# Transformer decoder layer: causal self-attention, masked cross-attention, gated feed-forward

A Trainium2 kernel in raw Bass, and a series of changes to it. Each change is traced through the code, then its result is given.

The kernel software-pipelines batches: one phase runs the self-attention of batch `b` (parts "a"), the cross-attention and feed-forward of batch `rb = b - 1` (parts "r") and the first projections of batch `b + 1` (parts "n"). `SEQUENCE` gives the tensor, Activation and vector engines the same order of fills of three rotating PSUM banks. The tensor engine raises `gen_full` per fill, and a reader releases a bank through `gen_read`. The Activation engine does copies, exponentials and tanh, the vector engine does reductions, normalisation and residual sums, and Pool computes `rstd` for the four norms and the low halves of several operands, among them `H_s`. Semaphores with a fixed count per batch order most of the rest: a `Signal` between engines, a `Chain` for dependent instructions of one engine.

## The inputs

The reference program's inputs, by name, type and shape:

~~~text
x: float32 [32, 256, 256]
ctx_1024: float32 [32, 77, 256]
mask_BxS2xS_ik0: int32 [32, 77, 256]
L0_attn_W_Q: float32 [256, 16, 64]
L0_attn_W_K: float32 [256, 8, 64]
L0_attn_W_V: float32 [256, 8, 64]
L0_attn_W_out: float32 [64, 16, 256]
L0_attn_b_out: float32 [256]
L0_xattn_ln_w: float32 [256]
L0_xattn_ln_b: float32 [256]
L0_xattn_Wq: float32 [256, 512]
L0_xattn_Wkv: float32 [256, 1024]
L0_xattn_Wout: float32 [512, 256]
L0_ffn_w_gate: int32 [768, 256]
L0_ffn_w_up: int32 [768, 256]
L0_ffn_w_down: int32 [256, 768]
~~~

## The kernel

This version passes the check below. Parts that the changes do not touch are left out, as marked.

~~~python
from contextlib import ExitStack
import concourse.bass as bass
from concourse import mybir
F32 = mybir.dt.float32
F32R = mybir.dt.float32r
I32 = mybir.dt.int32
ALU = mybir.AluOpType
ACT = mybir.ActivationFunctionType
AX_X = mybir.AxisListType.X
P = 128
EPS = 1e-5
NEG = -1e30
PAD_BIAS = -10000.0
TOP = 5
QUANT = 1.0 / 127.0
class Signal:
    def __init__(self, nc, ctx, name, per_batch, unit=1):
        self.sem = ctx.enter_context(nc.semaphore(name))
        self.per_batch = per_batch
        self.unit = unit
    def at(self, batch, count):
        value = (batch * self.per_batch + count) * self.unit
        return max(value, 0) if isinstance(value, int) else value
class Chain:
    def __init__(self, nc, ctx, name, per_batch):
        self.sem = ctx.enter_context(nc.semaphore(name))
        self.per_batch = per_batch
        self.n = 0
    def begin(self):
        self.n = 0
    def next(self):
        self.n += 1
        return self.sem
    def so_far(self, batch):
        return batch * self.per_batch + self.n
    def end(self):
        assert self.n == self.per_batch, (self.n, self.per_batch)
T_LAG, P_LAG = 2, 3
SEQUENCE = [
    ["S", "rXK", "rT10", "rT11"],
    ["S", "aQ2", "rXV"],
    ["T", "S", "rXQ0", "rXQ1"],
    ["T", "S", "rSIM00", "rSIM01", "P", "aQ3"],
    ["T", "S", "rSIM10", "rSIM11", "P"],
    ["T", "S", "rT200", "rT201", "P"],
    ["T", "S", "rXPV0", "rT210", "rT211", "P"],
    ["T", "S", "rXPV1", "P", "nQ0"],
    ["T", "nK0", "rXOUT", "P", "nQ1"],
    ["T", "nK1", "rT30", "rT31", "P", "rFFN0", "rFFN1"],
    ["P", "rFFN2", "rFFN3", "nV0", "rDOWN0", "rFFN4", "rFFN5", "aOUT", "nV1", "rDOWN1"],
]
BANKS = 3
class Phase:
    def __init__(self, b, parts, turn):
        self.b, self.rb, self.turn = b, b - 1, turn
        self.attn, self.rest, self.next = "a" in parts, "r" in parts, "n" in parts
        names = [n for step in SEQUENCE for n in step if n[0] in parts]
        assert len(names) % BANKS == 0
        self.turns = len(names) // BANKS
        self.index = {n: i for i, n in enumerate(names)}
    def step(self, i):
        pair = {"S": i, "T": i - T_LAG, "P": i - P_LAG}
        return [(n, pair.get(n)) for n in SEQUENCE[i] if n in self.index or (n in pair and self.attn)]
    def bank(self, name):
        return self.index[name] % BANKS
    def full(self, name):
        return self.turn * BANKS + self.index[name] + 1
    def read(self, *names, before=None):
        counts = {}
        for name in names + (before,) * (before is not None):
            turns = self.index[name] // BANKS + (name != before)
            counts[self.bank(name)] = max(turns, counts.get(self.bank(name), 0))
        return [(bank, self.turn + turns) for bank, turns in counts.items()]
def decoder_layer(nc, x, xT, ctxT, maskT, wq, wk, wv, wo, b_out, ln_w, ln_b, xwq, xwkv, xwo, wg, wu, wd, out):
    B, S, D = x.shape
    V = ctxT.shape[2]
    KD = D // P
    T = S // P
    HE = wq.shape[1]
    KE = wk.shape[1]
    E = 64
    NP = HE // P
    NJ = KE // P
    XE = xwq.shape[1]
    XP = XE // P
    XH = XE // E
    HID = wg.shape[1]
    KH = HID // P
    SCALE = E ** -0.5
    NORMS = 4
    PAIR = T * S + T * P
    def phases(eng, body):
        start = Phase(-1, "n", 0)
        first = Phase(0, "an", start.turns)
        full = Phase(1, "arn", start.turns + first.turns)
        last = Phase(B - 1, "ar", full.turn + (B - 2) * full.turns)
        end = Phase(B, "r", last.turn + last.turns)
        body(start)
        body(first)
        with eng.Fori(1, B - 1) as b:
            body(Phase(b, "arn", b * full.turns + (full.turn - full.turns)))
        body(last)
        body(end)
    with ExitStack() as ctx:
        def sb(name, shape, dt=F32):
            return ctx.enter_context(nc.sbuf_tensor(name, shape, dt))
        def signal(name, per_batch, unit=1):
            return Signal(nc, ctx, name, per_batch, unit)
        def halves(name, shape):
            return sb(name + "_hi", shape, F32R), sb(name + "_lo", shape, F32R)
# ... lines 111 to 119 left out
        wu_s = halves("wu", [P, KD, HID])
        wd_s = halves("wd", [P, KH, D])
        lnw = sb("lnw", [P, KD])
        lnb = sb("lnb", [P, KD])
# ... lines 124 to 132 left out
        QT = sb("QT", [P, 2, 2, S])
        KB = sb("KB", [P, NJ, 2, S])
        Vt = sb("Vt", [P, T, KE])
        SM = sb("SM", [P, 2, PAIR])
        least = sb("least", [P, 2, 4])
        total = sb("total", [P, 2, 4])
        PT = sb("PT", [P, 2, PAIR])
        Z_s = halves("Z", [P, NP, S])
        X = sb("X", [P, T, D])
        XN = sb("XN", [P, T * D])
        XN_t = XN[:, :].rearrange("p (t d) -> p t d", t=T)
        Y = sb("Y", [P, T, D])
# ... lines 145 to 156 left out
        KX = sb("KX", [P, XP, 2 * V])
        VX = sb("VX", [P, XE])
        SX = sb("SX", [P, XH, V])
        PX = sb("PX", [P, XH, P])
        pmax = sb("pmax", [P, 3, XH])
        den = sb("den", [P, 2, XH])
        QX = sb("QX", [P, XH * P])
        QX_q = QX[:, :].rearrange("p (c s) -> p c s", c=XP)
        QX_p = QX[:, :].rearrange("p (h s) -> p h s", h=XH)
        G = sb("G", [P, 2, S])
        H_s = halves("H", [P, KH // 2, S])
        ZX_s = [z[:, NP - XP:NP, :] for z in Z_s]
        stage = [PX[:, :, :].rearrange("p h s -> p (h s)"), QX[:, :]]
        def bank(name):
            return ctx.enter_context(nc.psum_tensor(name, [P, 512], F32))
# ... lines 172 to 185 left out
        gen_full = ctx.enter_context(nc.semaphore("gen_full"))
        gen_read = [ctx.enter_context(nc.semaphore(f"gen_read{i}")) for i in range(BANKS)]
# ... lines 188 to 200 left out
        xn_ready = signal("xn_ready", 1)
        moments_a = signal("moments_a", 2)
        rstd_a = signal("rstd_a", 2)
        dve_a = Chain(nc, ctx, "dve_a", NP + 3)
        pool_a = Chain(nc, ctx, "pool_a", 2)
        moments_r = signal("moments_r", 2)
        rstd_r = signal("rstd_r", 2)
# ... lines 208 to 216 left out
        x2_ready = signal("x2_ready", 1)
        tanh_done = signal("tanh_done", KH)
        h_high = signal("h_high", KH)
        h_low = signal("h_low", KH)
        out_ready = signal("out_ready", 1)
        waited = ctx.enter_context(nc.semaphore("waited"))
# ... lines 223 to 230 left out
        def stage_of(n):
            _, _, per, cols = weights[n]
            flat = stage[n % 2][:, 0:per * cols].rearrange("p (k n) -> p k n", k=per)
            return flat if weights[n][0].dtype == F32 else flat.bitcast(I32)
        EARLY = 4
# ... lines 236 to 238 left out
        SETS = 10
        def halves_view(t):
            return t.rearrange("p (c s) -> p c s", c=2)
        block = ctx.enter_context(nc.Block())
        @block.sync
        def _(sp):
            def load_xT(b):
                sp.wait_ge(xT_high.sem, xT_high.at(b, 0))
                sp.wait_ge(xT_low.sem, xT_low.at(b, 0))
                sp.dma_start(xT_in[:, :, :], xT[b].rearrange("(k p) s -> p k s", p=P)).then_inc(xT_loaded.sem, 16)
            def load_x(b):
                sp.wait_ge(moments_a.sem, moments_a.at(b, -1))
                sp.dma_start(x_in[:, :, :], x[b].rearrange("(t p) d -> p t d", p=P)).then_inc(x_loaded.sem, 16)
            def load_ctx(b):
                if not isinstance(b, int) or b > 0:
                    sp.wait_ge(s_full.sem, s_full.at(b, 5))
                sp.dma_start(ctx_in[:, :, 0:V], ctxT[b].rearrange("(k p) v -> p k v", p=P)).then_inc(ctx_loaded.sem, 16)
                sp.wait_ge(mask_read.sem, mask_read.at(b, 0))
                sp.dma_start(mask_in[:, :, :], maskT[b].rearrange("(t p) v -> p t v", p=P)).then_inc(mask_loaded.sem, 16)
            def store(b):
                sp.wait_ge(out_ready.sem, out_ready.at(b, 1))
                sp.dma_start(out[b].rearrange("(t p) d -> p t d", p=P), Y[:, :, :]).then_inc(y_free.sem, 16)
# ... lines 261 to 286 left out
        def _(pe):
            def split_product(o, left, right, first=True, last=True):
                pe.matmul(o, left[0], right[0], start=first, stop=False)
                pe.matmul(o, left[0], right[1], start=False, stop=False)
                return pe.matmul(o, left[1], right[0], start=False, stop=last)
            def project(o, left, right, k_tiles):
                for k in range(k_tiles):
                    ins = split_product(o, left(k), right(k), k == 0, k == k_tiles - 1)
                return ins
            def tile_of(parts, cols):
                return lambda k: [part[:, k, cols] for part in parts]
            def body(ph):
                b, rb = ph.b, ph.rb
                whole = slice(None)
                def inputs_of(name):
                    kind, last = name[1:], name[-1]
                    if kind[:3] == "SIM":
                        return f"rXQ{last}", "rXK"
                    if kind[:3] == "XPV":
                        return "rXV", f"rT2{last}0", f"rT2{last}1"
                    if kind == "XOUT":
                        return "rXPV0", "rXPV1"
                    if kind[:3] == "FFN":
                        return "rT30", "rT31"
                    return ()
                def fill(name):
                    for bank, value in ph.read(*inputs_of(name), before=name):
                        pe.wait_ge(gen_read[bank], value)
                    ps = gen[ph.bank(name)]
                    two = halves_view(ps[:, :])
# ... lines 317 to 374 left out
                    elif kind[:4] == "DOWN":
                        half = KH // 2
                        pe.wait_ge(h_low.sem, h_low.at(rb, half * (c + 1)))
                        for t in range(T):
# ... lines 379 to 381 left out
                def scores(i):
                    q = QT[:, i // 2 % 2, i % 2, :]
                    if i >= NP // 2:
                        for bank, value in ph.read(f"aQ{i // 2}"):
                            pe.wait_ge(gen_read[bank], value)
                    for t in range(T):
                        keys = P * (t + 1)
                        pe.wait_ge(s_masked.sem, s_masked.at(b, 2 * i + t - 1))
                        pe.matmul(s_ps[t][:, 0:2 * keys], q[:, t * P:(t + 1) * P], KB[:, i // 2, :, 0:keys],
                                  start=True, stop=True).then_inc(s_full.sem, 1)
# ... lines 392 to 405 left out
                def values(i):
# ... lines 407 to 418 left out
                    ins.then_inc(z_full.sem, 1)
                if ph.attn and not ph.rest:
                    for bank in range(BANKS):
                        pe.wait_ge(gen_read[bank], ph.turn)
                for i in range(len(SEQUENCE)):
                    for name, pair in ph.step(i):
# ... lines 425 to 430 left out
                        else:
                            if name == "nQ0":
                                pe.wait_ge(xT_high.sem, xT_high.at(b + 1, 1))
                                pe.wait_ge(xT_low.sem, xT_low.at(b + 1, 1))
                            if not ph.attn and ph.next:
                                pe.wait_ge(w_low.sem, {"Q": 2, "K": 3, "V": 4}[name[1]])
                            if not ph.rest and name == "aOUT":
                                pe.wait_ge(w_low.sem, len(weights))
                                pe.wait_ge(small_in.sem, 16 * 4)
# ... lines 440 to 444 left out
        def _(act):
            def copy(o, i):
                return act.activation(o, i, ACT.Copy)
            def split_weight(n):
                act.wait_ge(staged[n % 2].sem, staged[n % 2].at(0, n // 2 + 1))
                copy(weights[n][1][0], stage_of(n)).then_inc(w_high.sem, 1)
            def body(ph):
                b, rb = ph.b, ph.rb
                def gated_high(m):
                    for bank, value in ph.read(f"rFFN{m}"):
                        act.wait_ge(gen_read[bank], value)
                    if m == KH // 2:
                        act.wait_ge(gen_full, ph.full("rDOWN0"))
                    copy(H_s[0][:, m % (KH // 2), :], G[:, m % 2, :]).then_inc(h_high.sem, 1)
                def fill(name):
                    ps = gen[ph.bank(name)]
                    read_out = gen_read[ph.bank(name)]
                    kind, c = name[1:], int(name[-1]) if name[-1].isdigit() else 0
                    if kind[:4] == "DOWN":
                        gated_high(KH // 2 * (c + 1) - 1)
                    if kind[0] == "V" or kind in ("OUT", "XV", "XOUT") or kind[:3] == "SIM" or kind[:4] == "DOWN":
                        return
                    act.wait_ge(gen_full, ph.full(name))
                    if kind[0] == "Q":
                        copy(QT[:, c % 2, :, :], halves_view(ps[:, :])).then_inc(read_out, 1)
                    elif kind[0] == "K":
                        for h in range(2):
                            rows = slice(h * E, (h + 1) * E)
                            ins = copy(KB[rows, 2 * c:2 * c + 2, h, :], halves_view(ps[rows, :]))
                        ins.then_inc(read_out, 1)
                    elif kind[:2] == "T1":
                        act.wait_ge(gen_full, ph.full("rT11"))
                        act.activation(XN[:, c * S:(c + 1) * S], ps[:, 0:S], ACT.Identity, scale=lnw[:, c:c + 1],
                                       bias=lnb[:, c:c + 1]).then_inc(read_out, 1)
                        if c == 1:
                            for bank, value in ph.read("rT10", "rT11"):
                                act.wait_ge(gen_read[bank], value)
                            copy(NT_s[0][:, :, :], halves_view(XN[:, :])).then_inc(nt_high.sem, 1)
                    elif kind == "XK":
                        for h in range(2):
                            rows = slice(h * E, (h + 1) * E)
                            ins = copy(KX[rows, :, h * V:(h + 1) * V],
                                       ps[rows, :].rearrange("p (m v) -> p m v", m=XP)[:, :, 0:V])
                        ins.then_inc(read_out, 1)
                    elif kind[:2] == "XQ":
                        copy(QX_q[:, 2 * c:2 * c + 2, :], halves_view(ps[:, :])).then_inc(read_out, 1)
                    elif kind[:2] == "T2":
                        copy(QX_p[:, 4 * c:4 * c + 4, :], ps[:, :].rearrange("p (h s) -> p h s", h=4))\
                            .then_inc(read_out, 1)
                    elif kind[:3] == "XPV":
                        copy(ZX_s[0][:, :, c * P:(c + 1) * P], ps[:, :].rearrange("p (m s) -> p m s", m=XP))\
                            .then_inc(zx_high.sem, 1)
                    elif kind[:2] == "T3":
                        copy(NT_s[0][:, c, :], ps[:, 0:S]).then_inc(nt_high.sem, 1)
                    elif kind[:3] == "FFN":
                        if c >= 2:
                            act.wait_ge(h_low.sem, h_low.at(rb, c - 1))
                        act.activation(G[:, c % 2, :], ps[:, 0:S], ACT.Tanh, scale=0.5 * QUANT)\
                            .then_inc(tanh_done.sem, 1)
                        if c % (KH // 2) > 0:
                            gated_high(c - 1)
                def exps(i):
                    act.wait_ge(s_masked.sem, s_masked.at(b, 2 * i + 2))
                    sm = SM[:, i % 2, :]
                    for n, (at, keys) in enumerate(((0, P), (P, P), (2 * P, S), (2 * P + S, S))):
                        part = sm[:, at:at + keys]
                        ins = act.activation(part, part, ACT.Exp, scale=-1.0, bias=least[:, i % 2, n:n + 1],
                                             accum_out=total[:, i % 2, n:n + 1])
                    ins.then_inc(exp_done.sem, 1)
                def context_exps(t):
                    act.wait_ge(sx_shifted.sem, sx_shifted.at(rb, t + 1))
                    act.activation(SX[:, :, :], SX[:, :, :], ACT.Exp)
                    act.activation(pmax[:, 2, :], pmax[:, 1, :], ACT.Exp).then_inc(sx_exp.sem, 1)
                def split_x():
                    act.wait_ge(xT_loaded.sem, xT_loaded.at(b + 1, 1))
                    copy(xT_s[0][:, :, :], xT_in[:, :, :]).then_inc(xT_high.sem, 1)
                if ph.next and not ph.attn:
                    split_x()
                if ph.rest:
                    act.wait_ge(ctx_loaded.sem, ctx_loaded.at(rb, 1))
                    copy(ctx_s[0][:, :, :], ctx_in[:, :, :]).then_inc(ctx_high.sem, 1)
                for i in range(len(SEQUENCE)):
                    for name, pair in ph.step(i):
# ... lines 528 to 537 left out
                        else:
                            fill(name)
                            if name in ("rSIM01", "rSIM11"):
                                context_exps(int(name[4]))
                    if ph.next and ph.attn and i == 5:
                        split_x()
                    if ph.attn and not ph.rest:
                        for n in late_weights[i]:
                            split_weight(n)
# ... lines 547 to 552 left out
        def _(dve):
            def split_weight(n):
                dve.wait_ge(w_high.sem, w_high.at(0, n + 1))
                high, low = weights[n][1]
                dve.tensor_tensor(low, stage_of(n), high.bitcast(F32), ALU.subtract).then_inc(w_low.sem, 1)
            def stand_alone():
                dve.sem_inc(waited, 1)
            def body(ph):
# ... lines 561 to 563 left out
                def moments_of(src, k, chain, batch, ready):
                    for t in range(T):
                        ins = dve.bn_stats(stats[:, k, t, :], src[:, t, :])
                    ins.then_inc(chain.next(), 1)
                    dve.wait_ge(chain.sem, chain.so_far(batch))
                    stand_alone()
                    for t in range(T):
                        ins = dve.bn_aggr(moments[:, k, t, :], stats[:, k, t, :])
                    ins.then_inc(ready.sem, 1)
                def normed(dst, src, k):
                    for t in range(T):
                        ins = dve.tensor_scalar(dst[:, t, :], src[:, t, :], moments[:, k, t, 0:1],
                                                rstd[:, k, t:t + 1], ALU.subtract, ALU.mult)
                    return ins
# ... lines 578 to 583 left out
                                                     ALU.mult, ALU.add)
                    ins.then_inc(dve_r.next(), 1)
                    dve.wait_ge(dve_r.sem, dve_r.so_far(rb))
                    found = taken[:, :, V - 1]
                    dve.tensor_scalar(count[:, :, 0], found, -1.0, float(TOP), ALU.mult, ALU.add)
                    dve.tensor_scalar(count[:, :, 1], found, float(TOP), NEG, ALU.is_ge, ALU.mult).then_inc(dve_r.next(), 1)
                    dve.wait_ge(dve_r.sem, dve_r.so_far(rb))
                    dve.tensor_scalar(count[:, :, 0], count[:, :, 0], 0.0, None, ALU.max)
                    dve.tensor_scalar(pad_bias[:, :], count[:, :, 1], PAD_BIAS, None, ALU.add)
                    dve.scalar_tensor_tensor(out=taken[:, :, :], in0=taken[:, :, :], scalar=float(TOP),
                                                        in1=allowed[:, :, :], op0=ALU.is_le, op1=ALU.mult).then_inc(dve_r.next(), 1)
                    dve.wait_ge(dve_r.sem, dve_r.so_far(rb))
                    dve.tensor_scalar(taken[:, :, :], taken[:, :, :], -1.0, -NEG, ALU.add, ALU.mult)\
                        .then_inc(mask_read.sem, 1)
                def context_shift(t):
                    for bank, value in ph.read(f"rSIM{t}0", f"rSIM{t}1"):
                        dve.wait_ge(gen_read[bank], value)
                    dve.tensor_reduce(pmax[:, 0, :], SX[:, :, :], AX_X, ALU.max).then_inc(dve_r.next(), 1)
                    dve.wait_ge(dve_r.sem, dve_r.so_far(rb))
                    dve.tensor_scalar(pmax[:, 0, :], pmax[:, 0, :], pad_bias[:, t:t + 1], None, ALU.max).then_inc(dve_r.next(), 1)
                    dve.wait_ge(dve_r.sem, dve_r.so_far(rb))
                    dve.tensor_scalar(pmax[:, 1, :], pmax[:, 0, :], -1.0, pad_bias[:, t:t + 1], ALU.mult, ALU.add)
                    dve.tensor_tensor(SX[:, :, :], SX[:, :, :], pmax[:, 0, :].unsqueeze(2).broadcast_to([P, XH, V]),
                                      ALU.subtract).then_inc(sx_shifted.sem, 1)
                def context_probs(t):
                    dve.wait_ge(sx_exp.sem, sx_exp.at(rb, t + 1))
                    dve.tensor_reduce(den[:, 0, :], SX[:, :, :], AX_X, ALU.add).then_inc(dve_r.next(), 1)
                    dve.wait_ge(dve_r.sem, dve_r.so_far(rb))
                    dve.scalar_tensor_tensor(out=den[:, 1, :], in0=pmax[:, 2, :], scalar=count[:, t, 0:1],
                                                        in1=den[:, 0, :], op0=ALU.mult, op1=ALU.add).then_inc(dve_r.next(), 1)
                    dve.wait_ge(dve_r.sem, dve_r.so_far(rb))
                    dve.reciprocal(den[:, 0, :], den[:, 1, :]).then_inc(dve_r.next(), 1)
                    dve.wait_ge(dve_r.sem, dve_r.so_far(rb))
                    if t > 0:
                        dve.wait_ge(gen_full, ph.full(f"rT2{t - 1}1"))
                    dve.tensor_tensor(PX[:, :, 0:V], SX[:, :, :], den[:, 0, :].unsqueeze(2).broadcast_to([P, XH, V]),
                                      ALU.mult).then_inc(px_ready.sem, 1)
                def fill(name):
                    ps = gen[ph.bank(name)]
                    two = halves_view(ps[:, :])
                    read_out = gen_read[ph.bank(name)]
                    kind, c = name[1:], int(name[-1]) if name[-1].isdigit() else 0
                    if kind[0] == "V":
                        dve.wait_ge(gen_full, ph.full(name))
                        dve.tensor_copy(Vt[:, c, :], ps[:, :]).then_inc(read_out, 1)
                    elif kind == "OUT":
                        dve.wait_ge(x_biased.sem, x_biased.at(b, 1))
                        dve.wait_ge(gen_full, ph.full(name))
                        dve.tensor_tensor(X[:, :, :], two, x_in[:, :, :], ALU.add).then_inc(read_out, 1)
                    elif kind == "T11":
                        dve.wait_ge(nt_high.sem, nt_high.at(rb, 1))
                        dve.tensor_tensor(NT_s[1][:, :, :], halves_view(XN[:, :]), NT_s[0][:, :, :].bitcast(F32),
                                          ALU.subtract).then_inc(nt_low.sem, 1)
                    elif kind == "XV":
                        dve.wait_ge(gen_full, ph.full(name))
                        dve.tensor_copy(VX[:, :], ps[:, :]).then_inc(read_out, 1)
                    elif kind[:3] == "SIM":
                        t = int(kind[3])
                        if name == "rSIM00":
                            dve.wait_ge(mask_read.sem, mask_read.at(rb, 1))
                        if t > 0:
                            dve.wait_ge(px_ready.sem, px_ready.at(rb, t))
                        dve.wait_ge(gen_full, ph.full(name))
                        dve.scalar_tensor_tensor(out=SX[:, 4 * c:4 * c + 4, :],
                                                 in0=ps[:, 0:4 * V].rearrange("p (h v) -> p h v", h=4), scalar=SCALE,
                                                 in1=taken[:, t, :].unsqueeze(1).broadcast_to([P, 4, V]),
                                                 op0=ALU.mult, op1=ALU.add).then_inc(read_out, 1)
                    elif kind[:3] == "XPV":
                        dve.wait_ge(zx_high.sem, zx_high.at(rb, c + 1))
                        cols = slice(c * P, (c + 1) * P)
                        dve.tensor_tensor(ZX_s[1][:, :, cols], ps[:, :].rearrange("p (m s) -> p m s", m=XP),
                                          ZX_s[0][:, :, cols].bitcast(F32), ALU.subtract).then_inc(read_out, 1)
                    elif kind == "XOUT":
                        dve.wait_ge(gen_full, ph.full(name))
                        dve.tensor_tensor(X[:, :, :], two, X[:, :, :], ALU.add).then_inc(read_out, 1)
                        for bank, value in ph.read(name):
                            dve.wait_ge(gen_read[bank], value)
                        moments_of(X, 2, dve_r, rb, moments_r)
                        dve.wait_ge(rstd_r.sem, rstd_r.at(rb, 1))
                        normed(X, X, 2).then_inc(x2_ready.sem, 1)
                    elif kind[:2] == "T3":
                        dve.wait_ge(nt_high.sem, nt_high.at(rb, 2 + c))
                        dve.tensor_tensor(NT_s[1][:, c, :], ps[:, 0:S], NT_s[0][:, c, :].bitcast(F32),
                                          ALU.subtract).then_inc(read_out, 1)
                    elif kind[:3] == "FFN":
                        dve.wait_ge(tanh_done.sem, tanh_done.at(rb, c + 1))
                        g = G[:, c % 2, :]
                        dve.scalar_tensor_tensor(out=g, in0=g, scalar=1.0, in1=ps[:, 0:S],
                                                            op0=ALU.add, op1=ALU.mult).then_inc(dve_r.next(), 1)
                        dve.wait_ge(dve_r.sem, dve_r.so_far(rb))
                        dve.tensor_tensor(g, ps[:, S:2 * S], g, ALU.mult).then_inc(read_out, 1)
                    elif kind == "DOWN0":
                        dve.wait_ge(y_free.sem, y_free.at(rb, 1))
                        dve.wait_ge(gen_full, ph.full(name))
                        dve.scalar_tensor_tensor(out=Y[:, :, :], in0=two, scalar=0.5 * QUANT ** 3, in1=X[:, :, :],
# ... lines 679 to 685 left out
                    for t in range(T):
                        keys = P * (t + 1)
                        dve.wait_ge(s_full.sem, s_full.at(b, 2 * i + t + 1))
                        stand_alone()
                        for h in range(2):
                            at = 2 * P * t + h * keys
                            ins = dve.tensor_tensor_reduce(SM[:, i % 2, at:at + keys],
                                                           s_ps[t][:, h * keys:(h + 1) * keys],
                                                           causal[:, S - keys:S], -SCALE, -3 * NEG, ALU.add, ALU.min,
                                                           least[:, i % 2, 2 * t + h:2 * t + h + 1])
                        ins.then_inc(s_masked.sem, 1)
                def first_normed():
                    dve.wait_ge(rstd_a.sem, rstd_a.at(b, 1))
                    normed(X, X, 0).then_inc(dve_a.next(), 1)
                    dve.wait_ge(dve_a.sem, dve_a.so_far(b))
                    moments_of(X, 1, dve_a, b, moments_a)
                def normalised(i):
                    dve.wait_ge(exp_done.sem, exp_done.at(b, i + 1))
                    dve.reciprocal(total[:, i % 2, :], total[:, i % 2, :]).then_inc(dve_a.next(), 1)
                    dve.wait_ge(dve_a.sem, dve_a.so_far(b))
                    for n, (at, keys) in enumerate(((0, P), (P, P), (2 * P, S), (2 * P + S, S))):
                        part = SM[:, i % 2, at:at + keys]
                        ins = dve.tensor_scalar(part, part, total[:, i % 2, n:n + 1], None, ALU.mult)
                    ins.then_inc(p_ready.sem, 1)
                for i in range(len(SEQUENCE)):
                    if ph.attn and 1 <= i <= NP:
                        normalised(i - 1)
                    for name, pair in ph.step(i):
                        if name == "T":
                            dve.wait_ge(pt_full.sem, pt_full.at(b, 2 * pair + 2))
                            dve.wait_ge(z_full.sem, z_full.at(b, pair - 1))
                            dve.tensor_copy(PT[:, pair % 2, 2 * S:PAIR], pt_ps[1][:, 0:2 * P])\
                                .then_inc(pt1_ready.sem, 1)
                        elif name == "S":
                            masked(pair)
                        elif name == "P":
                            if pair % 2:
                                dve.wait_ge(z_high.sem, z_high.at(b, (pair + 1) // 2))
                                dve.tensor_tensor(Z_s[1][:, pair - 1:pair + 1, :], halves_view(z_ps[:, :]),
                                                  Z_s[0][:, pair - 1:pair + 1, :].bitcast(F32),
                                                  ALU.subtract).then_inc(z_low.sem, 1)
                        else:
                            if name == "rT10":
                                dve.wait_ge(rstd_a.sem, rstd_a.at(rb, 2))
                                normed(XN_t, X, 1).then_inc(xn_ready.sem, 1)
                            if name == "rSIM10":
                                context_probs(0)
                            if name == "rDOWN1" and ph.attn:
                                first_normed()
                            fill(name)
                            if name in ("rSIM01", "rSIM11"):
                                context_shift(int(name[4]))
                            if name == "aOUT":
                                for bank, value in ph.read(name):
                                    dve.wait_ge(gen_read[bank], value)
                                moments_of(X, 0, dve_a, b, moments_a)
                    if ph.rest and i == 2:
                        masks()
                    if ph.rest and i == 5:
                        context_probs(1)
                    if ph.attn and not ph.rest:
                        for n in late_weights[i]:
                            split_weight(n)
                if ph.attn and not ph.rest:
                    first_normed()
                if ph.attn:
                    dve_a.end()
                if ph.rest:
                    for bank, value in ph.read("rDOWN1"):
                        dve.wait_ge(gen_read[bank], value)
                    moments_of(Y, 3, dve_r, rb, moments_r)
                if ph.rest:
                    dve.wait_ge(rstd_r.sem, rstd_r.at(rb, 2))
                    normed(Y, Y, 3).then_inc(out_ready.sem, 1)
                    dve_r.end()
                if ph.attn and not ph.rest:
                    dve.wait_ge(pool_set.sem, SETS + 1)
            for n in range(EARLY):
                split_weight(n)
            dve.wait_ge(pool_set.sem, pool_set.at(0, SETS))
            phases(dve, body)
        @block.gpsimd
        def _(pool):
            def body(ph):
                b, rb = ph.b, ph.rb
                pool_a.begin()
                pool_r.begin()
                def inverse_deviation(k, chain, batch, moments_ready, rstd_ready, count):
                    pool.wait_ge(moments_ready.sem, moments_ready.at(batch, count))
                    pool.tensor_tensor(var[:, k, :], moments[:, k, :, 1], eps[:, :], ALU.add)\
                        .then_inc(chain.next(), 1)
                    pool.wait_ge(chain.sem, chain.so_far(batch))
                    pool.tensor_tensor(rstd[:, k, :], var[:, k, :], minus_half[:, :], ALU.pow)\
                        .then_inc(rstd_ready.sem, 1)
                if ph.rest:
                    pool.wait_ge(ctx_high.sem, ctx_high.at(rb, 1))
                    pool.tensor_tensor(ctx_s[1][:, :, :], ctx_in[:, :, :], ctx_s[0][:, :, :].bitcast(F32),
                                       ALU.subtract).then_inc(ctx_low.sem, 1)
                if ph.next:
                    pool.wait_ge(xT_high.sem, xT_high.at(b + 1, 1))
                    pool.tensor_tensor(xT_s[1][:, :, :], xT_in[:, :, :], xT_s[0][:, :, :].bitcast(F32),
                                       ALU.subtract).then_inc(xT_low.sem, 1)
                if ph.attn:
                    pool.wait_ge(x_loaded.sem, x_loaded.at(b, 1))
                    pool.tensor_tensor(x_in[:, :, :], x_in[:, :, :], bias[:, :].unsqueeze(1).broadcast_to([P, T, D]),
                                       ALU.add).then_inc(x_biased.sem, 1)
                if ph.attn and not ph.rest:
                    pool.wait_ge(w_low.sem, len(weights))
                    pool.memset(PX[:, :, :], 0.0).then_inc(pool_set.sem, 1)
                if ph.rest:
                    inverse_deviation(2, pool_r, rb, moments_r, rstd_r, 1)
                    for m in range(KH):
                        pool.wait_ge(h_high.sem, h_high.at(rb, m + 1))
                        slot = m % (KH // 2)
                        pool.tensor_tensor(H_s[1][:, slot, :], G[:, m % 2, :], H_s[0][:, slot, :].bitcast(F32),
                                           ALU.subtract).then_inc(h_low.sem, 1)
                if ph.attn:
                    inverse_deviation(0, pool_a, b, moments_a, rstd_a, 1)
                    inverse_deviation(1, pool_a, b, moments_a, rstd_a, 2)
                if ph.rest:
                    inverse_deviation(3, pool_r, rb, moments_r, rstd_r, 2)
            pool.memset(Y[:, :, :], 0.0).then_inc(y_free.sem, 16)
            zeros = [ident, ctx_in, KB, causal, KX]
            for z in zeros:
                pool.memset(z[tuple([slice(None)] * len(z.shape))], 0.0).then_inc(pool_set.sem, 1)
            pool.memset(ones[:, :], 1.0).then_inc(pool_set.sem, 1)
            pool.memset(minus_half[:, :], -0.5).then_inc(pool_set.sem, 1)
            pool.memset(eps[:, :], EPS).then_inc(pool_set.sem, 1)
            pool.wait_ge(pool_set.sem, pool_set.at(0, 8))
            pool.affine_select(out=ident[:, :], in_=ident[:, :], compare_op=ALU.not_equal, fill=1.0, base=0,
                               pattern=[[-1, P]], channel_multiplier=1).then_inc(pool_set.sem, 1)
            pool.affine_select(out=causal[:, P:S], in_=causal[:, P:S], compare_op=ALU.is_ge, fill=NEG, base=0,
                               pattern=[[-1, P]], channel_multiplier=1).then_inc(pool_set.sem, 1)
            pool.wait_ge(small_in.sem, small_in.at(0, 4))
            phases(pool, body)
_ORDER = ["x", "xT", "ctxT", "maskT", "wq", "wk", "wv", "wo", "b_out", "ln_w", "ln_b", "xwq", "xwkv", "xwo",
          "wg", "wu", "wd"]
def kernel(x, ctx_1024, mask_BxS2xS_ik0, L0_attn_W_Q, L0_attn_W_K, L0_attn_W_V, L0_attn_W_out, L0_attn_b_out,
           L0_xattn_ln_w, L0_xattn_ln_b, L0_xattn_Wq, L0_xattn_Wkv, L0_xattn_Wout, L0_ffn_w_gate, L0_ffn_w_up,
           L0_ffn_w_down):
    import numpy as np
    import concourse.bacc as bacc
    from concourse.bass_utils import run_bass_kernel_spmd
    def lay(a, *axes):
        return np.ascontiguousarray(np.transpose(np.asarray(a), axes))
    D, NH, E = L0_attn_W_Q.shape
    pairs = (NH // 4, 2, 2)
    wq = lay(np.asarray(L0_attn_W_Q).reshape(D, *pairs, E), 0, 1, 3, 2, 4).reshape(D, NH * E)
    wo = lay(np.asarray(L0_attn_W_out).reshape(E, *pairs, D), 1, 3, 2, 0, 4).reshape(NH * E, D)
    arrays = {
        "x": lay(x, 0, 1, 2), "xT": lay(x, 0, 2, 1), "ctxT": lay(ctx_1024, 0, 2, 1),
        "maskT": lay(mask_BxS2xS_ik0, 0, 2, 1),
        "wq": wq, "wk": lay(L0_attn_W_K, 0, 1, 2).reshape(D, -1), "wv": lay(L0_attn_W_V, 0, 1, 2).reshape(D, -1),
        "wo": wo, "b_out": lay(L0_attn_b_out, 0), "ln_w": lay(np.asarray(L0_xattn_ln_w).reshape(-1, P), 1, 0),
        "ln_b": lay(np.asarray(L0_xattn_ln_b).reshape(-1, P), 1, 0),
        "xwq": lay(L0_xattn_Wq, 0, 1), "xwkv": lay(L0_xattn_Wkv, 0, 1), "xwo": lay(L0_xattn_Wout, 0, 1),
        "wg": lay(L0_ffn_w_gate, 1, 0), "wu": lay(L0_ffn_w_up, 1, 0), "wd": lay(L0_ffn_w_down, 1, 0),
    }
    nc = bacc.Bacc("TRN2", target_bir_lowering=False, num_devices=1)
    inputs = {f"in_{n}": arrays[n] for n in _ORDER}
    args = [nc.dram_tensor(n, a.shape, mybir.dt.from_np(a.dtype), kind="ExternalInput").ap()
            for n, a in inputs.items()]
    out = nc.dram_tensor("out", x.shape, F32, kind="ExternalOutput").ap()
    decoder_layer(nc, *args, out)
# ... lines 850 to 852 left out
~~~

## The check

Each version is built for the chip and then run in the instruction-level simulator with its race detector on. The run must end, and the outputs must be finite and agree with the reference within bounds. A version can fail by a data race (a PSUM bank conflict among them), a semaphore race, a deadlock, NaN or inf, wrong values, a read of memory that it has not written, or a refusal by the build. The simulator fills memory that was never written with NaN and refuses most reads of bytes that still belong to an earlier tile.

## Change 1, to the kernel above

~~~diff
--- before.py
+++ after.py
@@ -47,7 +47,7 @@
     ["T", "S", "rXPV1", "P", "nQ0"],
     ["T", "nK0", "rXOUT", "P", "nQ1"],
     ["T", "nK1", "rT30", "rT31", "P", "rFFN0", "rFFN1"],
-    ["P", "rFFN2", "rFFN3", "nV0", "rDOWN0", "rFFN4", "rFFN5", "aOUT", "nV1", "rDOWN1"],
+    ["P", "rFFN2", "rFFN3", "rDOWN0", "aOUT", "rFFN4", "rFFN5", "nV0", "nV1", "rDOWN1"],
 ]
 BANKS = 3
 class Phase:
@@ -628,6 +628,9 @@
                         dve.tensor_copy(Vt[:, c, :], ps[:, :]).then_inc(read_out, 1)
                     elif kind == "OUT":
                         dve.wait_ge(x_biased.sem, x_biased.at(b, 1))
+                        if ph.rest:
+                            for bank, value in ph.read("rDOWN0"):
+                                dve.wait_ge(gen_read[bank], value)
                         dve.wait_ge(gen_full, ph.full(name))
                         dve.tensor_tensor(X[:, :, :], two, x_in[:, :, :], ALU.add).then_inc(read_out, 1)
                     elif kind == "T11":
@@ -730,7 +733,7 @@
                                 normed(XN_t, X, 1).then_inc(xn_ready.sem, 1)
                             if name == "rSIM10":
                                 context_probs(0)
-                            if name == "rDOWN1" and ph.attn:
+                            if name == "rFFN5" and ph.attn:
                                 first_normed()
                             fill(name)
                             if name in ("rSIM01", "rSIM11"):
@@ -795,11 +798,15 @@
                 if ph.rest:
                     inverse_deviation(2, pool_r, rb, moments_r, rstd_r, 1)
                     for m in range(KH):
+                        if ph.attn and m == KH - 2:
+                            inverse_deviation(0, pool_a, b, moments_a, rstd_a, 1)
+                        if ph.attn and m == KH - 1:
+                            inverse_deviation(1, pool_a, b, moments_a, rstd_a, 2)
                         pool.wait_ge(h_high.sem, h_high.at(rb, m + 1))
                         slot = m % (KH // 2)
                         pool.tensor_tensor(H_s[1][:, slot, :], G[:, m % 2, :], H_s[0][:, slot, :].bitcast(F32),
                                            ALU.subtract).then_inc(h_low.sem, 1)
-                if ph.attn:
+                if ph.attn and not ph.rest:
                     inverse_deviation(0, pool_a, b, moments_a, rstd_a, 1)
                     inverse_deviation(1, pool_a, b, moments_a, rstd_a, 2)
                 if ph.rest:
~~~

The last step fills `aOUT` before `rFFN4`, moves `nV0` later, runs `first_normed` at `rFFN5`, adds a `rDOWN0` wait and interleaves norms 0 and 1 into Pool's `H_s` loop. Two things are to be checked: whether the waits on `moments_a`, `rstd_a`, `h_high` and `h_low` form no cycle, and whether the `rDOWN0` read of `X` completes before `aOUT` overwrites it.

`KH` is 6, so Pool takes norm 0 behind `h_low` 4 and norm 1 behind `h_low` 5. The Activation engine waits for `h_low.at(rb, c - 1)`, at most 4; the tensor engine needs 3 for `rDOWN0` and 6 for `rDOWN1`. The first `moments_a` count follows `aOUT`, behind `rDOWN0`, so `h_low` 3 suffices. Norm 0 then raises `rstd_a`, and `first_normed`, before `rFFN5`, raises the second `moments_a`. `gated_high(4)` needs the read of `rFFN4`, and `gated_high(5)` that of `rFFN5`; neither read needs `h_low` 5 or 6. Every wait points backwards, so there is no cycle.

`rDOWN0` takes `in1=X[:, :, :]`, and `aOUT`, the next fill, writes `X`. With parts "arn", `rDOWN0` has index 29: `ph.read` names bank 2 at `ph.turn` + 10. With "ar" it has index 25: bank 1 at `ph.turn` + 9. That count is the release of this very fill, and the Trainium skill's PSUM page has engine-attached updates fire on completion, so `X` has been read before the addition.

Verdict: it passes the check.

Result: the version passed the check.

## Change 2, to the kernel above

~~~diff
--- before.py
+++ after.py
@@ -795,11 +795,15 @@
                 if ph.rest:
                     inverse_deviation(2, pool_r, rb, moments_r, rstd_r, 1)
                     for m in range(KH):
+                        if ph.attn and m == KH - 2:
+                            inverse_deviation(0, pool_a, b, moments_a, rstd_a, 1)
+                        if ph.attn and m == KH - 1:
+                            inverse_deviation(1, pool_a, b, moments_a, rstd_a, 2)
                         pool.wait_ge(h_high.sem, h_high.at(rb, m + 1))
                         slot = m % (KH // 2)
                         pool.tensor_tensor(H_s[1][:, slot, :], G[:, m % 2, :], H_s[0][:, slot, :].bitcast(F32),
                                            ALU.subtract).then_inc(h_low.sem, 1)
-                if ph.attn:
+                if ph.attn and not ph.rest:
                     inverse_deviation(0, pool_a, b, moments_a, rstd_a, 1)
                     inverse_deviation(1, pool_a, b, moments_a, rstd_a, 2)
                 if ph.rest:
~~~

In phases with attention and rest, Pool's `inverse_deviation` calls for norms 0 and 1 move from after the `H_s` loop to before its last two iterations. Two things are to be checked: whether the vector engine can signal both counts of `moments_a` without needing the last two `h_low` increments, and whether `pool_a` and `rstd_a` still advance by two per batch in every phase with attention.

`KH` is 6, so Pool takes norm 0 behind `h_low` 4 and norm 1 behind `h_low` 5. The vector engine raises the first `moments_a` count after `aOUT` and the second in `first_normed`, before `rDOWN1`. On the way it fills `rFFN4` and `rFFN5`, whose tanh waits for `h_low.at(rb, c - 1)`: 3 and 4. The tensor engine needs 3 for `rDOWN0` and 6 only for `rDOWN1`, which it fills after `aOUT` and `nV1`. `first_normed` itself waits for the first `rstd_a`, raised before m = 4. Neither `moments_a` count needs m = 4 or m = 5, and `gated_high(4)` and `gated_high(5)` wait only for the reads of `rFFN4` and `rFFN5`, which the vector engine does before `aOUT`.

With parts "an" the block after the loop makes the two calls. With "arn" and "ar" the loop makes them, at m = 4 and m = 5, and the block is skipped. "n" and "r" make none. So `pool_a` and `rstd_a` stand at 2b + 1 and 2b + 2 after the two calls, which equals `chain.so_far(batch)` and `rstd_a.at(b, 1)`, `rstd_a.at(b, 2)`.

Verdict: it passes the check.

Result: the version passed the check.

## Change 3, on top of change 1

~~~diff
--- before.py
+++ after.py
@@ -733,7 +733,7 @@
                                 normed(XN_t, X, 1).then_inc(xn_ready.sem, 1)
                             if name == "rSIM10":
                                 context_probs(0)
-                            if name == "rFFN5" and ph.attn:
+                            if name == "rDOWN1" and ph.attn:
                                 first_normed()
                             fill(name)
                             if name in ("rSIM01", "rSIM11"):
~~~

The vector engine now calls `first_normed` before filling `rDOWN1` instead of before filling `rFFN5`, and Pool's order stays. Two things are to be checked: whether the vector engine can reach `first_normed` while Pool holds its last `h_low` increment behind the second count of `moments_a`, and whether `rstd_a` gets its first count for the batch without needing anything after that call.

Pool runs m = 0 to 4 and then waits for the second `moments_a` before it raises `h_low` to 6. After `aOUT`, the vector engine's fills ahead of `first_normed` are `rFFN4`, `rFFN5` and, with parts "arn", `nV0` and `nV1`. The tanh of the first two waits for `h_low` 3 and 4. With parts "arn", `nV0` and `nV1` have indices 33 and 34, so the tensor engine fills them once `aOUT` (bank 0) and `rFFN4` (bank 1) are read. Only `rDOWN1` needs `h_low` 6, and it stands behind all four on the tensor engine as well. The vector engine therefore reaches the call with `h_low` at 5 at most.

The first `rstd_a` count comes from Pool before m = 4. It needs `h_high` 4 and the first `moments_a`. `gated_high(3)` runs in `rFFN4` once `rFFN3` is read and `rDOWN0` is full, and the tensor engine fills `rDOWN0` at `h_low` 3. That `moments_a` count is raised right after `aOUT`, before `first_normed` by four fills with "arn" and by two with "ar". The call gets its count, raises the second `moments_a`, and Pool then releases m = 5 for `rDOWN1`.

Verdict: it passes the check.

Result: the version passed the check.
